# A change to a kernel

A Trainium2 kernel in raw Bass. Each change is traced through the code before it is run; then its result is given, and at the end why.

## The inputs

The reference program's inputs, by name, type and shape:

~~~text
L0_attn_x: float32 [2, 1024, 128]
L0_attn_ln_w: float32 [128]
L0_attn_ln_b: float32 [128]
L0_attn_qkv_w: float32 [384, 128]
L0_attn_qkv_b: float32 [384]
L0_attn_out_w: float32 [128, 128]
L0_attn_out_b: float32 [128]
L0_ffn_gate_w: float32 [128, 64]
L0_ffn_gate_b: float32 [64]
L0_ffn_w1: float32 [64, 128, 512]
L0_ffn_b1: float32 [64, 512]
L0_ffn_w2: float32 [64, 512, 128]
L0_ffn_b2: float32 [64, 128]
L1_attn_W_rvk: float32 [384, 128]
L1_attn_W_out: float32 [128, 128]
L1_attn_time_decay: float32 [128]
L1_attn_time_first: float32 [128]
L1_ffn_Wg: float32 [128, 8]
L1_ffn_W1: float32 [8, 128, 256]
L1_ffn_b1: float32 [8, 256]
L1_ffn_W2: float32 [8, 256, 128]
L1_ffn_b2: float32 [8, 128]
~~~

## The kernel

This version passes the check below. Parts that the changes do not touch are left out, as marked.

~~~python
from contextlib import ExitStack
import concourse.bass as bass
from concourse import mybir
ALU = mybir.AluOpType
ACT = mybir.ActivationFunctionType
AX = mybir.AxisListType.X
F32 = mybir.dt.float32
F16 = mybir.dt.float16
BF16 = mybir.dt.bfloat16
U32 = mybir.dt.uint32
I32 = mybir.dt.int32
P = 128
D = 128
# ... lines 14 to 16 left out
def build(nc, x_d, ln_w_d, ln_b_d, qkv_w_d, qkv_b_d, out_w_d, out_b_d, gate_w_d, gate_b_d, w1_d, b1_d, w2_d, b2_d,
          rvk_w_d, rout_w_d, decay_d, first_d, wg_d, mw1_d, mb1_d, mw2_d, mb2_d, out_d):
    B, N, _ = x_d.shape
    T = B * N
    NT = T // P
    CH = 4
    NC = NT // CH
    BLK = CH * P
    HEADS, HD = 16, 8
    HG = 4
    NHG = HEADS // HG
    NG = NC * NHG
    KT_TILES = N // P
    VW = 16
# ... lines 31 to 39 left out
    EARLY = N // BLK
    PBUF = 4
# ... lines 42 to 64 left out
    with ExitStack() as ctx:
        def sb(name, shape, dt=F32):
            return ctx.enter_context(nc.sbuf_tensor(name, shape, dt))
        def sem(name):
            return ctx.enter_context(nc.semaphore(name))
        RA = sb("region_a", [P, 11776])
        RB = sb("region_b", [P, 20480])
# ... lines 72 to 74 left out
        X = carve(RA, 0, 2048).rearrange("p (t d) -> p t d", d=D)
        QKA = carve(RA, 2048, 4096).rearrange("p (s t d) -> p s t d", s=2, d=D)
        KS = carve(RA, 6144, 1024, F16).rearrange("p (n w d) -> p n w d", w=4, d=HD)
        QS = carve(RA, 7168, 1024, F16).rearrange("p (n w d) -> p n w d", w=4, d=HD)
# ... lines 79 to 81 left out
        RANK = carve(RA, 0, 1536, F16).rearrange("p (k t r) -> p k t r", k=TOPK, r=CAP)
        WHO = carve(RA, 6144, 1536, F16).rearrange("p (k t e) -> p k t e", k=TOPK, e=E0)
        RW = 2816
        ring_w1 = [carve(RA, RW * i, 1024).rearrange("p (e n) -> p e n", e=2) for i in range(RING)]
        ring_w2 = [carve(RA, RW * i + 1024, 1024).rearrange("p (e c d) -> p e c d", e=2, d=D) for i in range(RING)]
# ... lines 87 to 91 left out
        MW2 = carve(RA, 2048, 2048).rearrange("p (e c d) -> p e c d", e=E1, d=D)
        KT = carve(RB, 0, 4096, F16).rearrange("p (g n) -> p g n", g=NHG)
        QT = carve(RB, 4096, 4096, F16).rearrange("p (g n) -> p g n", g=NHG)
        VA = carve(RB, 8192, 4096).rearrange("p (t h w) -> p t h w", h=HEADS, w=VW)
        PR = carve(RB, 12288, 8192).rearrange("p (a j n) -> p a j n", a=PBUF, j=HG)
        HN = carve(RB, 12288, 2048).rearrange("p (t d) -> p t d", d=D)
        XNT = carve(RB, 14336, 1024).rearrange("p (a n) -> p a n", a=2)
        HT = carve(RB, 15360, 1024).rearrange("p (a n) -> p a n", a=2)
        TMPs = [TMP, carve(RB, 16384, 1024)]
        KSs = [KS, carve(RB, 17408, 1024, F16).rearrange("p (n w d) -> p n w d", w=4, d=HD)]
        QSs = [QS, carve(RB, 18432, 1024, F16).rearrange("p (n w d) -> p n w d", w=4, d=HD)]
# ... lines 103 to 107 left out
        BASE = sb("base", [P, NT, D])
        XN = sb("xn", [P, NT, D])
        ident = sb("ident", [P, P])
        ident16 = sb("ident16", [P, P], F16)
        before = sb("before", [P, P], BF16)
        ones = sb("ones", [P, P], BF16)
        iota_e = sb("iota_e", [P, E0])
# ... lines 115 to 122 stand in the diff
        out_b = sb("out_b", [P, D])
        WG = sb("wg", [P, E1])
        MB2 = sb("mb2", [E1, D])
        ST = sb("bn", [P, NT, 6])
# ... lines 127 to 149 left out
        OH = sb("heads_out", [P, NC, CH, NHG, 32])
        OTs = sb("av_out", [P, 2, BLK])
        STG = sb("x1_rows", [P, 2560])
        HB = sb("h_rows", [P, RING, H0])
# ... lines 154 to 156 left out
        Y = MIO[:, RING * P:2 * RING * P].rearrange("p (i d) -> p i d", d=D)
        y_even, y_odd = XN[:].rearrange("p t d -> p (t d)")[:, 0:CH * TOPK * D], sb("y_rows", [P, CH * TOPK * D])[:]
        YGS = [r.rearrange("p (t k d) -> p t k d", k=TOPK, d=D) for r in (y_even, y_odd)]
        KSL = sb("k_split", [P, 1024])
        NL = sb("norms_late", [P, NC - EARLY, 128])
        def halves(words):
            return words.bitcast(F16).rearrange("p (n w d) -> p n w d", w=4, d=HD)
# ... lines 164 to 166 left out
        XN2 = carve(STG, 0, 512).rearrange("p (t d) -> p t d", d=D)
        XN2T = carve(STG, 512, 2048).rearrange("p (c n) -> p c n", c=NC)
        GTT = XN[:].rearrange("p t d -> p (t d)")[:, CH * TOPK * D:CH * TOPK * D + BLK]
        OTT = KSL[:, 0:BLK]
# ... lines 171 to 181 left out
        PP, AA, BB = (HB[:].rearrange("p i n -> p (i n)")[:, (BLK + 1) * i:(BLK + 1) * (i + 1)] for i in range(3))
        NEGW = sb("neg_w", [P, 1])
        ps = [ctx.enter_context(nc.psum_tensor(f"bank{i}", [P, 512], F32)) if i > 3 else None for i in range(8)]
        S = ctx.enter_context(nc.psum_tensor("scores", [P, HG, 512], F32))
# ... lines 186 to 194 stand in the diff
            ot_ps ot_sb x1_ps x1_sb var2_ready std2_ready xn2_ready xn2t_ps xn2t_sb lg2_ps l8_ready p8_exp g_ready
            rvk_ps kx_sb vx_sb er_sb gt_ps gt_sb d_ready d_exp combined first_combined pool_wkv rw_ready decay_exp up2 relu_done down2 acc_done fin_ps fin_sb""".split()
        s = {n: sem(n) for n in names}
        x_in = [sem(f"x_in{c}") for c in range(NC)]
# ... lines 199 to 212 left out
        def _(sp):
            for c in range(NC):
                sp.dma_start(X[:, CH * c:CH * c + CH, :], x_v[:, CH * c:CH * c + CH, :]).then_inc(x_in[c], 16)
            sp.dma_start(WL[:, 3], out_w_d).then_inc(s["w_in"], 16)
            sp.dma_start(qkv_b[:], qkv_b_d.partition_broadcast(P)).then_inc(s["c_in"], 16)
# ... lines 218 to 221 left out
            for dst, src in ((WL1[:, 0:3], rvk_w_d.rearrange("(j p) d -> p j d", p=P)), (WL1[:, 3], rout_w_d),
                             (SMALL[0:16], mb1_d.rearrange("e (c p) -> (e c) p", p=P)),
                             (SMALL[16:17], decay_d.unsqueeze(0)), (SMALL[17:18], first_d.unsqueeze(0))):
                sp.dma_start(dst, src).then_inc(s["w1_in"], 16)
            sp.wait_ge(s["xn_ready"], NC)
# ... lines 227 to 241 left out
            sp.wait_ge(s["late_split"], 2 * (NC - EARLY))
# ... lines 243 to 271 left out
        def _(pool):
            link = chain(pool, "pool_chain")
            g = nc.gpsimd
            link(g.memset(ident[:], 0.0))
            g.affine_select(out=ident[:], in_=ident[:], compare_op=ALU.not_equal, fill=1.0, base=0,
                            pattern=[[-1, P]], channel_multiplier=1).then_inc(s["const_ready"], 1)
            link(g.memset(VA, 0.0))
            g.memset(VA[:, :, :, HD:HD + 1], 1.0).then_inc(s["const_ready"], 1)
            link(g.memset(ident16[:], 0.0))
            g.affine_select(out=ident16[:], in_=ident16[:], compare_op=ALU.not_equal, fill=1.0, base=0,
# ... lines 282 to 284 left out
            g.affine_select(out=before[:], in_=before[:], compare_op=ALU.is_gt, fill=0.0, base=0,
                            pattern=[[1, P]], channel_multiplier=-1)
            g.iota(iota_e[:], [[1, E0]], base=0, channel_multiplier=0, allow_small_or_imprecise_dtypes=True)
            g.iota(TOK[:], [[P, NT]], base=0, channel_multiplier=1, allow_small_or_imprecise_dtypes=True
# ... lines 289 to 295 stand in the diff
            for c in range(EARLY):
# ... lines 297 to 310 stand in the diff
                g.tensor_tensor(BASE[:, rows, :], X[:, rows, :], XN[:, rows, :], ALU.add).then_inc(s["base_done"], 1)
            for c in range(NC):
                rows = slice(CH * c, CH * c + CH)
                pool.wait_ge(s["base_done"], NC)
                g.tensor_tensor(BASE[:, rows, :], BASE[:, rows, :], out_b[:].unsqueeze(1).to_broadcast([P, CH, D]), ALU.add
# ... lines 316 to 318 left out
            pool.wait_ge(s["late_split"], 2 * (NC - EARLY))
# ... lines 320 to 332 left out
            def combine(c):
                pool.wait_ge(gathered[c], 16 * TOPK * CH)
                chunk = slice(CH * c, CH * c + CH)
                n = (TOPK + 1) * (c - 2)
                y = YGS[c % 2]
                g.tensor_tensor(y, y, GE[:, chunk, :].unsqueeze(3).to_broadcast([P, CH, TOPK, D]), ALU.mult
                                ).then_inc(s["combined"], 1)
                for k in range(TOPK):
                    pool.wait_ge(s["combined"], n + k + 1)
                    g.tensor_tensor(BASE[:, chunk, :], BASE[:, chunk, :], y[:, :, k, :], ALU.add).then_inc(s["combined"], 1)
            def mix(c):
# ... lines 344 to 346 left out
                g.tensor_tensor(D2, KX, PP[:, 1:BLK + 1], ALU.subtract).then_inc(s["pool_wkv"], 1)
                pool.wait_ge(s["d_ready"], 4 * c + 3)
                g.tensor_tensor(F1, PP[:, 0:BLK], PM, ALU.subtract).then_inc(s["pool_wkv"], 1)
# ... lines 350 to 365 left out
            mix(2)
            mix(3)
        @block.scalar
# ... lines 369 to 375 stand in the diff
                a.activation(SD[:, CH * c:CH * c + CH], VE[:, CH * c:CH * c + CH], ACT.Sqrt).then_inc(s["std_ready"], 1)
            def deviations2(n, tiles):
                act.wait_ge(s["hvar_ready"], n)
                a.activation(RH[:, tiles], V2[:, tiles], ACT.Sqrt, bias=EPS[:]).then_inc(s["hstd_ready"], 1)
            def normed_rows(c):
                act.wait_ge(s["hscale_ready"], min(c, 2) + 1)
                for t in range(CH * c, CH * c + CH):
                    last = a.activation(HN[:, t, :], X[:, t, :], ACT.Identity, bias=NB[:, t:t + 1], scale=RH[:, t:t + 1])
                last.then_inc(s["hn_ready"], 1)
            def gate_cols(c):
                act.wait_ge(s["xnt_ps"], c + 1)
                if c >= 2:
                    act.wait_ge(s["lg_ps"], c - 1)
                a.activation(XNT[:, c % 2], ps[c % 2][:], ACT.Copy).then_inc(s["xnt_sb"], 1)
# ... lines 390 to 399 stand in the diff
                             QKA[:, :, CH * c:CH * c + CH, :].rearrange("p s t d -> p s (t d)"), ACT.Square).then_inc(s["sq_ready"], 1)
# ... lines 401 to 415 stand in the diff
            deviations(2)
            normed_rows(0)
# ... lines 418 to 450 stand in the diff
                for h in range(2):
# ... lines 452 to 457 stand in the diff
                                 ).then_inc(s["exp_done"], 1)
            def gelus(G):
                for i in range(RING):
                    act.wait_ge(s["htr_sb"], RING * G + (i + 1))
                    a.activation(HTS[:, i], HTS[:, i], ACT.Gelu).then_inc(s["gelu_done"], 1)
            def sqrt2(c):
                act.wait_ge(s["var2_ready"], c - 1)
                a.activation(SD[:, 0:CH], MV[:, 0:CH, 1], ACT.Sqrt).then_inc(s["std2_ready"], 1)
            def before_norm(c):
# ... lines 467 to 473 stand in the diff
            def keys(c):
                if c:
                    act.wait_ge(s["rw_ready"], c)
                act.wait_ge(s["rvk_ps"], 3 * c + 1)
                a.activation(KX, ps[6][:], ACT.Copy).then_inc(s["kx_sb"], 1)
# ... lines 479 to 481 left out
            def values_in(c):
                act.wait_ge(s["rvk_ps"], 3 * c + 2)
                a.activation(VX, ps[5][:], ACT.Copy).then_inc(s["vx_sb"], 1)
# ... lines 485 to 487 left out
            def gates_cols(c):
                act.wait_ge(s["gt_ps"], c + 1)
                a.activation(GTT[0:E1], ps[5][0:E1], ACT.Copy).then_inc(s["gt_sb"], 1)
# ... lines 491 to 500 left out
            def relus(c, e):
                for k in range(HC1):
# ... lines 503 to 506 left out
                    a.activation(HS[:, e % 2, k], ps[2 * (e % 2) + k][:], ACT.Relu, bias=COL[:, HC1 * e + k:HC1 * e + k + 1]
# ... lines 508 to 547 left out
        def _(dve):
            link = chain(dve, "dve_chain")
            v = nc.vector
            def variances(c):
# ... lines 552 to 558 left out
                v.tensor_scalar(VE[:, CH * c:CH * c + CH], MV[:, CH * c:CH * c + CH, 1], LN_EPS, None, ALU.add).then_inc(s["var_ready"], 1)
            def normalise(c):
                dve.wait_ge(s["std_ready"], c + 1)
# ... lines 562 to 564 left out
                last.then_inc(s["xn_ready"], 1)
            def variances2(tiles):
                link(v.tensor_tensor(V2[:, tiles], MV[:, tiles, 1], RS[:, tiles], ALU.mult))
                v.tensor_tensor(V2[:, tiles], V2[:, tiles], RS[:, tiles], ALU.mult).then_inc(s["hvar_ready"], 1)
            def scales2(n, tiles):
                dve.wait_ge(s["hstd_ready"], n)
                link(v.reciprocal(RH[:, tiles], RH[:, tiles]))
                link(v.tensor_tensor(RH[:, tiles], RH[:, tiles], RS[:, tiles], ALU.mult))
                v.scalar_tensor_tensor(NB[:, tiles], MV[:, tiles, 0], -1.0, RH[:, tiles], ALU.mult, ALU.mult).then_inc(s["hscale_ready"], 1)
# ... lines 574 to 577 left out
            variances2(slice(0, CH))
            variances(2)
            scales2(1, slice(0, CH))
            normalise(1)
            variances2(slice(CH, 2 * CH))
            variances(3)
            scales2(2, slice(CH, 2 * CH))
            normalise(2)
            normalise(3)
            variances2(slice(2 * CH, NT))
            scales2(3, slice(2 * CH, NT))
            def square_sums(c):
# ... lines 590 to 604 stand in the diff
            def split_cols(c, dst, bank, ready, done):
                dve.wait_ge(s[ready], c + 1)
                v.tensor_copy(dst[:, :, BLK * c:BLK * c + BLK], S[:, bank:bank + 2].rearrange("p b n -> p (b n)").bitcast(F16)
                              .rearrange("p (g n) -> p g n", g=NHG)).then_inc(s[done], 1)
            def keys_cols(c):
# ... lines 610 to 615 stand in the diff
                v.reciprocal(NS[:], NS[:]).then_inc(s["inv_ready"], 1)
                dve.wait_ge(s["inv_ready"], c + 1)
                ka = QKA[:, 1, CH * c:CH * c + CH, :].rearrange("p t (h d) -> p (t h) d", d=HD)
                v.tensor_tensor(ka, ka, NS[:, 64:128].unsqueeze(2).to_broadcast([P, CH * HEADS, HD]), ALU.mult).then_inc(s["kn_ready"], 1)
            def low_keys(c):
                dve.wait_ge(s["hi_k"], c + 1)
                k = KSs[c % 2]
                ka = QKA[:, 1, CH * c:CH * c + CH, :].rearrange("p t (h d) -> p (t h) d", d=HD)
                v.tensor_tensor(k[:, :, 1:4:2, :], ka.unsqueeze(2).to_broadcast([P, CH * HEADS, 2, HD]), k[:, :, 0:4:2, :],
                                ALU.subtract).then_inc(s["lo_k"], 1)
            projected(0)
            projected(1)
            square_sums(0)
            projected(2)
# ... lines 630 to 645 stand in the diff
                link(v.tensor_scalar(NL[:], NL[:], NORM_EPS, None, ALU.max))
                link(v.reciprocal(NL[:], NL[:]))
            def late_split(c, si):
                n = CH * HEADS
                parts = {1: (late_k[c - EARLY], slice(0, 4, 2), slice(1, 4, 2)), 0: (late_q[c - EARLY], slice(0, 2), slice(2, 4))}
                dst, hi, lo = parts[si]
                x = QKA[:, si, CH * c:CH * c + CH, :].rearrange("p t (h d) -> p (t h) d", d=HD)
                inv = NL[:, c - EARLY, 64 * si:64 * si + 64].unsqueeze(2).to_broadcast([P, n, HD])
                link(v.tensor_tensor(x, x, inv, ALU.mult))
                x2 = x.unsqueeze(2).to_broadcast([P, n, 2, HD])
                link(v.tensor_copy(dst[:, :, hi, :], x2))
                v.tensor_tensor(dst[:, :, lo, :], x2, dst[:, :, hi, :], ALU.subtract).then_inc(s["late_split"], 1)
            def late_cols(i, c):
                dve.wait_ge(s["late_ps"], i + 1)
                dst = (QT if i % 2 else KT)[:, :, BLK * c:BLK * c + BLK]
                for h in range(2):
                    last = v.tensor_copy(dst[:, 2 * h:2 * h + 2, :], ps[5 + h][:].bitcast(F16).rearrange("p (g n) -> p g n", g=2))
                last.then_inc(s["late_sb"], 1)
            def evacuate(g):
                dve.wait_ge(s["av_done"], KT_TILES * (g + 1))
# ... lines 666 to 668 left out
            def divide(g):
# ... lines 670 to 672 left out
                link(v.reciprocal(sums, o[:, :, :, HD]))
                for t in range(CH):
                    last = v.tensor_tensor(OH[:, g // NHG, t, g % NHG, :].rearrange("p (j d) -> p j d", d=HD), o[:, t, :, 0:HD],
                                           sums[:, t, :].unsqueeze(2).to_broadcast([P, HG, HD]), ALU.mult)
                last.then_inc(s["ep_used"], 1)
# ... lines 678 to 690 stand in the diff
            for k in range(TOPK):
                last = v.tensor_tensor(EQ[:, k], iota_e[:].unsqueeze(1).to_broadcast([P, NT, E0]),
                                       IXF[:, :, k:k + 1].to_broadcast([P, NT, E0]), ALU.is_equal)
            link(last)
            link(v.tensor_tensor(MH[:], EQ[:, 0], EQ[:, 1], ALU.add))
            link(v.tensor_tensor(MH[:], MH[:], EQ[:, 2], ALU.add))
            link(v.memset(MPRE[:, 0, :], 0.0))
            for t in range(1, NT):
                last = v.tensor_tensor(MPRE[:, t, :], MPRE[:, t - 1, :], MH[:, t - 1, :], ALU.add)
# ... lines 700 to 703 left out
            link(v.tensor_reduce(GS[:], GE[:], AX, ALU.add))
            link(v.reciprocal(GS[:], GS[:]))
            link(v.tensor_tensor(GE[:], GE[:], GS[:].unsqueeze(2).to_broadcast([P, NT, TOPK]), ALU.mult))
            def slots():
# ... lines 708 to 710 left out
                for k in range(TOPK):
                    for h in range(2):
                        rows = slice(NT // 2 * h, NT // 2 * (h + 1))
                        last = v.tensor_tensor(tmp[:, rows, :], ps[5 + h][:].rearrange("p (t e) -> p t e", e=E0), EQ[:, k, rows, :], ALU.mult)
                    link(last)
                    link(v.tensor_reduce(POS[:, k, :], tmp, AX, ALU.add))
# ... lines 717 to 719 left out
                link(v.scalar_tensor_tensor(SLF[:], ix, float(CAP), SLF[:], ALU.mult, ALU.add))
                v.tensor_copy(SLG[:], SLF[:]).then_inc(s["ranked"], 1)
            def slot_hots():
                dve.wait_ge(s["ranked"], 1)
                for k in range(TOPK):
                    v.tensor_tensor(RANK[:, k], iota_e[:, 0:CAP].unsqueeze(1).to_broadcast([P, NT, CAP]),
                                    POS[:, k, :].unsqueeze(2).to_broadcast([P, NT, CAP]), ALU.is_equal)
                    v.tensor_tensor(WHO[:, k], EQ[:, k], TOK[:].unsqueeze(2).to_broadcast([P, NT, E0]), ALU.mult)
# ... lines 728 to 746 left out
            def moe_cols(G, i):
# ... lines 748 to 751 left out
                v.tensor_tensor(HTS[:, i].rearrange("p (c e n) -> p c e n", c=HC0, n=CAP), ps[5 + i % 2][:].rearrange("p (c e n) -> p c e n", c=HC0, n=CAP),
                                b1_cols[:, :, first:first + 2].unsqueeze(3).to_broadcast([P, HC0, 2, CAP]), ALU.add).then_inc(s["htr_sb"], 1)
            def moe_y(G):
# ... lines 755 to 758 left out
                v.tensor_tensor(Y, ps[7][:].rearrange("p (i d) -> p i d", d=D), ring_b2, ALU.add).then_inc(s["y_sb"], 1)
            def combine(c):
# ... lines 761 to 763 left out
                for k in range(TOPK):
                    for t in range(CH * c, CH * c + CH):
                        last = v.scalar_tensor_tensor(BASE[:, t, :], YGS[c % 2][:, t - CH * c, k, :], GE[:, t, k:k + 1], BASE[:, t, :], ALU.mult, ALU.add)
# ... lines 767 to 770 left out
            def x1_norm(c):
                chunk = slice(CH * c, CH * c + CH)
# ... lines 773 to 776 left out
                v.tensor_tensor(xs, xs, ps[5][:].rearrange("p (t d) -> p t d", d=D), ALU.add).then_inc(s["x1_sb"], 1)
# ... lines 778 to 784 left out
                if c >= 2:
                    v.tensor_scalar(MV[:, 0:CH, 1], MV[:, 0:CH, 1], LN_EPS, None, ALU.add).then_inc(s["var2_ready"], 1)
            def inverse_root():
                link(v.tensor_scalar(VN[:], MV[:, 0:CH, 1], LN_EPS, None, ALU.add))
                link(v.tensor_scalar(YN[:].bitcast(U32), VN[:].bitcast(U32), 1, None, ALU.logical_shift_right))
                link(v.tensor_scalar(YN[:].bitcast(I32), YN[:].bitcast(I32), -1.0, 1597463007.0, ALU.mult, ALU.add))
                for i in range(3):
                    link(v.scalar_tensor_tensor(TN[:], YN[:], -0.5, YN[:], ALU.mult, ALU.mult))
                    link(v.tensor_tensor(TN[:], TN[:], VN[:], ALU.mult))
                    link(v.scalar_tensor_tensor(YN[:] if i < 2 else RS[:, 0:CH], TN[:], 1.5, YN[:], ALU.add, ALU.mult))
# ... lines 795 to 802 left out
                for t in range(CH):
                    last = v.tensor_scalar(XN2[:, t, :], BASE[:, CH * c + t, :], MV[:, t, 0:1], RS[:, t:t + 1], ALU.subtract, ALU.mult)
                last.then_inc(s["xn2_ready"], 1)
            def attention_rows(c):
# ... lines 807 to 813 stand in the diff
            def keys(c):
                dve.wait_ge(s["rvk_ps"], 3 * c + 1)
                v.tensor_copy(KX, ps[6][:]).then_inc(s["kx_sb"], 1)
# ... lines 817 to 822 left out
            def gates_in(c):
# ... lines 824 to 826 left out
                v.tensor_tensor(L8[:], lg, S4[:].unsqueeze(2).to_broadcast([P, CH, E1]), ALU.subtract).then_inc(s["l8_ready"], 1)
            def gates(c):
                dve.wait_ge(s["p8_exp"], c + 1)
                link(v.tensor_reduce(S4[:], P8[:], AX, ALU.add))
                link(v.reciprocal(S4[:], S4[:]))
                link(v.tensor_tensor(P8[:], P8[:], S4[:].unsqueeze(2).to_broadcast([P, CH, E1]), ALU.mult))
# ... lines 833 to 840 left out
                iota = iota_e[:, 0:E1].unsqueeze(1).to_broadcast([P, CH, E1])
                v.tensor_tensor(g8, iota, I8F[:, :, 0:1].to_broadcast([P, CH, E1]), ALU.is_equal)
                link(v.tensor_tensor(L8[:], iota, I8F[:, :, 1:2].to_broadcast([P, CH, E1]), ALU.is_equal))
                link(v.tensor_tensor(g8, g8, L8[:], ALU.add))
                v.tensor_tensor(g8, g8, P8[:], ALU.mult).then_inc(s["g_ready"], 1)
            def time_mix(c):
                scan = v.tensor_tensor_scan
                dve.wait_ge(s["kx_sb"], c + 1)
                for st, first in ((PP, NEG_BIG), (AA, 0.0), (BB, 0.0)):
                    if (c * BLK) % N == 0:
                        last = v.memset(st[:, 0:1], first)
                    else:
                        last = v.tensor_copy(st[:, 0:1], st[:, BLK:BLK + 1])
                link(last)
                now, new = slice(0, BLK), slice(1, BLK + 1)
                scan(PP[:, new], NEGW[:].to_broadcast([P, BLK]), KX, PP[:, 0:1], ALU.add, ALU.max).then_inc(s["d_ready"], 1)
                dve.wait_ge(s["d_ready"], 4 * c + 1)
                v.scalar_tensor_tensor(D1, PP[:, now], NEGW[:], PP[:, new], ALU.add, ALU.subtract).then_inc(s["d_ready"], 1)
            def time_mix_first(c):
                now = slice(0, BLK)
                v.scalar_tensor_tensor(PM, KX, FIRST, PP[:, now], ALU.add, ALU.max).then_inc(s["d_ready"], 1)
                dve.wait_ge(s["d_ready"], 4 * c + 3)
                v.scalar_tensor_tensor(F2, KX, FIRST, PM, ALU.add, ALU.subtract).then_inc(s["d_ready"], 1)
# ... lines 864 to 894 left out
            def mixed(c):
                dve.wait_ge(s["fin_ps"], c + 1)
                xs = BASE[:, CH * c:CH * c + CH, :]
                v.tensor_tensor(xs, xs, ps[6][:].rearrange("p (t d) -> p t d", d=D), ALU.add).then_inc(s["fin_sb"], 1)
# ... lines 899 to 1016 left out
        def _(pe):
            mm, tr = nc.tensor.matmul, nc.tensor.transpose
            def turn(src, c, bank, ready, done, freed):
                pe.wait_ge(s[ready], c + 1)
                if c >= 2:
                    pe.wait_ge(s[freed], c - 1)
                for j in range(CH):
                    last = tr(ps[bank][:, P * j:P * j + P], src[:, CH * c + j, :], ident[:])
                last.then_inc(s[done], 1)
            def turn_xn(c):
                turn(XN, c, c % 2, "xn_ready", "xnt_ps", "xnt_sb")
            def turn_hn(c):
# ... lines 1029 to 1040 stand in the diff
                for j in range(CH):
                    last = mm(ps[7][:, P * j:P * j + P], XNT[:, c % 2, P * j:P * j + P], gate_w[:].rearrange("p h e -> p (h e)"), start=True, stop=True)
# ... lines 1043 to 1050 stand in the diff
            turn_hn(0)
            turn_xn(1)
            pe.wait_ge(s["wt_sb"], 2)
            pe.wait_ge(s["c_in"], 80)
            for c in range(NC):
                if 1 <= c < NC - 1:
                    turn_hn(c + 1)
                project(c)
                if c == 0:
                    turn_hn(1)
# ... lines 1061 to 1067 stand in the diff
            tr(ps[5][:, 0:18], SMALL[:], ident[0:18, 0:18]).then_inc(s["wt_ps"], 1)
            pe.wait_ge(s["const_ready"], 3)
# ... lines 1070 to 1076 stand in the diff
                        pe.wait_ge(s[freed], c)
                    cols = src.rearrange("p (t g j) w d -> p t g (j w d)", t=CH, g=NHG)
                    for g in range(NHG):
                        dst = S[:, bank + g // 2].bitcast(F16).rearrange("p (g t n) -> p g t n", g=2, t=CH)
# ... lines 1081 to 1086 stand in the diff
                    pe.wait_ge(s["late_sb"], i)
                    pe.wait_ge(s["slot_ready"], 1)
                else:
                    pe.wait_ge(s["ranked"], 1)
                cols = (late_q if i % 2 else late_k)[i // 2].rearrange("p (t g j) w d -> p t g (j w d)", t=CH, g=NHG)
                for g in range(NHG):
                    dst = ps[5 + g // 2][:].bitcast(F16).rearrange("p (g t n) -> p g t n", g=2, t=CH)
                    for t in range(CH):
                        last = tr(dst[:, g % 2, t, :], cols[:, t, g, :], ident16[:])
                last.then_inc(s["late_ps"], 1)
            def scores(n, h, first=False):
                g, st = n // KT_TILES, n % KT_TILES
                c, hg = g // NHG, g % NHG
                keys = slice(N * (c * BLK // N) + P * st, N * (c * BLK // N) + P * st + P)
                if not first:
                    pe.wait_ge(s["exp_done"], 2 * n + (h - 1))
                for j in (2 * h, 2 * h + 1):
                    head = slice(32 * j, 32 * j + 32)
                    last = mm(S[:, j], KT[head, hg, keys], QT[head, hg, BLK * c:BLK * c + BLK], start=True, stop=True)
                last.then_inc(s["qk_ready"], 1)
            def values(n, half):
                g, st = n // KT_TILES, n % KT_TILES
                tile = KT_TILES * (g // NHG * BLK // N) + st
# ... lines 1110 to 1113 left out
                cols = slice(BLK // 2 * half, BLK // 2 * (half + 1))
                for j in range(HG):
                    last = mm(AV[32 * j:32 * j + VW, cols], VA[:, tile, HG * (g % NHG) + j, :], PR[:, st % PBUF, j, cols],
                              start=(st == 0 and half == 0), stop=(st == KT_TILES - 1), skip_group_check=True)
                if half:
                    last.then_inc(s["av_done"], 1)
            def tokens_out(g, y=0):
# ... lines 1121 to 1123 left out
                for t in range(CH):
                    last = tr(ps[7][:, P * t:P * t + P], OTs[:, 1 - g % 2, P * t:P * t + P], ident[:])
                last.then_inc(s["ep_ps"], 1)
            def slots_in(G):
# ... lines 1128 to 1133 left out
                for i in range(RING):
                    last = tr(ps[5][:, P * i:P * i + P], ring_in[i], ident[:])
                last.then_inc(s["bt_ps"], 1)
            def up(G, i):
# ... lines 1138 to 1143 left out
                for e in range(2):
                    last = mm(ps[5 + i % 2][CAP * e:CAP * e + CAP, :], BT[:, P * i + CAP * e:P * i + CAP * e + CAP], ring_w1[i][:, e, :],
                              start=True, stop=True)
                last.then_inc(s["up_done"], 1)
            def hidden(G, i):
# ... lines 1149 to 1153 left out
                cols = HB[:, i].rearrange("p (m c) -> p c m", c=HC0)
                for c in range(HC0):
                    last = tr(ps[5 + i % 2][:, P * c:P * c + P], cols[:, c, :], ident[:])
                last.then_inc(s["htr_ps"], 1)
            def down(G, n, pairs):
                pe.wait_ge(s["ep_used"], tokens_issued(n))
                for i in pairs:
                    pe.wait_ge(s["gelu_done"], RING * G + (i + 1))
                    pe.wait_ge(ring_in_b[i], 16 * G + 16)
                    for c in range(HC0):
                        for e in range(2):
                            last = mm(ps[7][CAP * e:CAP * e + CAP, D * i:D * i + D],
                                      HTS[:, i, P * c + CAP * e:P * c + CAP * e + CAP], ring_w2[i][:, e, c, :],
                                      start=(c == 0), stop=(c == HC0 - 1), skip_group_check=True)
                if RING - 1 in pairs:
# ... lines 1169 to 1174 stand in the diff
                    last = mm(ps[5 + h][:], ones[:], MPRE[:, rows, :].rearrange("p t e -> p (t e)"), start=False, stop=True)
                last.then_inc(s["count_ready"], 1)
            def invert():
                pe.wait_ge(s["slots_ready"], 1)
                pe.wait_ge(s["late_sb"], 1)
                for k in range(TOPK):
                    for t in range(NT):
                        for odd in range(2):
                            last = mm(ps[6][CAP * odd:CAP * odd + CAP, 0:NPAIR], RANK[:, k, t, :], WHO[:, k, t, odd:E0:2],
                                      start=(k == 0 and t == 0), stop=(k == TOPK - 1 and t == NT - 1), skip_group_check=True)
                last.then_inc(s["inverted"], 1)
            def shifts():
                pe.wait_ge(s["b1_in"], 16)
                pe.wait_ge(s["late_sb"], 2 * (NC - EARLY))
                for c in range(HC0):
                    last = tr(ps[5][:, E0 * c:E0 * c + E0], b1_rows[:, c, :], ident[0:E0, 0:E0])
                last.then_inc(s["b1_ps"], 1)
            def attention_cols(c):
                pe.wait_ge(s["ep_used"], NHG * (c + 1))
                if c:
                    pe.wait_ge(s["er_sb"], c)
                for t in range(CH):
                    last = tr(ps[6][:, P * t:P * t + P], OH[:, c, t].rearrange("p g w -> p (g w)"), ident[:])
                last.then_inc(s["ot_ps"], 1)
            def attention_out(c):
                pe.wait_ge(s["ot_sb"], c + 1)
                if c:
                    pe.wait_ge(s["gt_sb"], c)
                for t in range(CH):
                    last = mm(ps[5][:, P * t:P * t + P], OTT[:, P * t:P * t + P], WT[:, 3, :], start=True, stop=True)
                last.then_inc(s["x1_ps"], 1)
            def normed(c):
# ... lines 1207 to 1209 left out
                for t in range(CH):
                    last = tr(ps[6][:, P * t:P * t + P], XN2[:, t, :], ident[:])
                last.then_inc(s["xn2t_ps"], 1)
            def rvk(c, j, bank):
                mm(ps[bank][:], WT[:, j, :], XN2T[:, c, :], start=True, stop=True).then_inc(s["rvk_ps"], 1)
# ... lines 1215 to 1234 left out
            def finish(c):
# ... lines 1236 to 1240 left out
                for t in range(CH):
                    cols = slice(P * t, P * t + P)
                    mm(ps[6][:, cols], RWT[c % 2][:, cols], WT[:, 7, :], start=(t == 0), stop=False, skip_group_check=True)
                for t in range(CH):
                    cols = slice(P * t, P * t + P)
                    last = mm(ps[6][:, cols], GTT[0:E1, cols], MB2[:], start=False, stop=True, skip_group_check=True)
                last.then_inc(s["fin_ps"], 1)
            def tile(n):
                g, st = divmod(n, KT_TILES)
# ... lines 1250 to 1278 left out
                    hidden(G, 3)
                    if G + 1 < ROUNDS:
                        slots_in(G + 1)
            pe.wait_ge(s["kt_sb"], EARLY)
# ... lines 1283 to 1296 stand in the diff
                    late_turn(0)
                if n == 22:
                    invert()
                if n in (25, 27, 29):
# ... lines 1301 to 1327 left out
            def up2(c, e):
                for k in range(HC1):
# ... lines 1330 to 1332 left out
                    mm(ps[2 * (e % 2) + k][:], MW1[:, e, P * k:P * k + P], XN2T[:, c, :], start=True, stop=True).then_inc(s["up2"], 1)
# ... lines 1334 to 1389 left out
~~~

## The check

Each version is built for the chip and then run in the instruction-level simulator with its race detector on. The run must end, and the outputs must be finite and agree with the reference within bounds. A version can fail by a data race, a semaphore race, a deadlock, NaN or inf, wrong values, a read of memory that it has not written, or a refusal by the build. The simulator fills memory that was never written with NaN and refuses most reads of bytes that still belong to an earlier tile.

## Change 1, to the kernel above

~~~diff
--- before.py
+++ after.py
@@ -115,8 +115,8 @@
         WL = TMP[:, 0:4 * P].rearrange("p (j n) -> p j n", n=P)
         WT = sb("w_cols", [P, 8, P])
         SMALL = sb("small_rows", [18, P])
-        LN_ROWS = sb("ln_rows", [2, P])
-        COL = sb("small_cols", [P, 20])
+        LN_ROWS = sb("ln_rows", [3, P])
+        COL = sb("small_cols", [P, 21])
         qkv_b = sb("qkv_b", [P, 3 * D])
         gate_w = sb("gate_w", [P, 2, E0])
         gate_b = sb("gate_b", [P, E0])
@@ -186,9 +186,9 @@
         for i in range(4):
             ps[i] = S[:, i]
         AV = ps[4]
-        DECAY, FIRST, LNW, LNB = (COL[:, 16 + i:17 + i] for i in range(4))
+        DECAY, FIRST, LNW, LNB, VB = (COL[:, 16 + i:17 + i] for i in range(5))
         names = """w_in c_in l1_in mw_in y_out const_ready xn_out base_done pool_chain dve_chain
-            var_ready std_ready xn_ready hvar_ready hstd_ready hscale_ready hn_ready w1_in wt_ps wt_sb xnt_ps xnt_sb hnt_ps ht_sb qkv_ps qkv_sb lg_ps lg_sb
+            var_ready std_ready xn_ready hvar_ready hstd_ready hscale_ready hn_ready w1_in wt_ps wt_sb xnt_ps xnt_sb hnt_ps ht_sb qkv_ps qkv_sb v_ps v_sb lg_ps lg_sb
             sq_ready nq_ready ns_ready inv_ready kn_ready qn_ready hi_k hi_q lo_k lo_q kt_ps qt_ps kt_sb qt_sb late_in late_sq late_std late_split late_ps late_sb
             qk_ready exp_done av_done a_evac ep_ps ep_used top_ready gexp_ready mask_ready count_ready slots_ready
             ranked inverted slot_ready b1_in b1_ps b1_sb b2_in bt_ps bt_sb up_done h_sb gelu_done htr_ps htr_sb down_done y_sb
@@ -289,7 +289,7 @@
                    ).then_inc(s["const_ready"], 1)
             pool.wait_ge(s["c_in"], 80)
             def late_squares(c):
-                pool.wait_ge(s["qkv_sb"], CH * (c + 1))
+                pool.wait_ge(s["qkv_sb"], 2 * (c + 1))
                 pool.wait_ge(s["nq_ready"], c % 2 + 1)
                 qk = QKA[:, :, CH * c:CH * c + CH, :].rearrange("p s t d -> p s (t d)")
                 g.tensor_tensor(TMPs[c % 2].rearrange("p (s n) -> p s n", s=2), qk, qk, ALU.mult).then_inc(s["late_in"], 1)
@@ -297,14 +297,13 @@
                 qa = QKA[:, 0, CH * c:CH * c + CH, :].rearrange("p t (h d) -> p (t h) d", d=HD)
                 pool.wait_ge(s["inv_ready"], c + 1)
                 g.tensor_tensor(qa, qa, NS[:, 0:64].unsqueeze(2).to_broadcast([P, CH * HEADS, HD]), ALU.mult).then_inc(s["qn_ready"], 1)
-                if c == EARLY - 1:
-                    late_squares(NC - 1)
                 pool.wait_ge(s["hi_q"], c + 1)
                 qs = QSs[c % 2]
                 g.tensor_tensor(qs[:, :, 2:4, :], qa.unsqueeze(2).to_broadcast([P, CH * HEADS, 2, HD]), qs[:, :, 0:2, :],
                                 ALU.subtract).then_inc(s["lo_q"], 1)
                 if c == 0:
                     late_squares(EARLY)
+                    late_squares(NC - 1)
             pool.wait_ge(s["xn_ready"], NC)
             for c in range(NC):
                 rows = slice(CH * c, CH * c + CH)
@@ -369,7 +368,8 @@
         def _(act):
             a = nc.scalar
             for dst, src in ((WL[:, 0:3], qkv_w_d.rearrange("(j p) d -> p j d", p=P)),
-                             (LN_ROWS[0:1], ln_w_d.unsqueeze(0)), (LN_ROWS[1:2], ln_b_d.unsqueeze(0))):
+                             (LN_ROWS[0:1], ln_w_d.unsqueeze(0)), (LN_ROWS[1:2], ln_b_d.unsqueeze(0)),
+                             (LN_ROWS[2:3], qkv_b_d[2 * D:3 * D].unsqueeze(0))):
                 act.dma_start(dst, src).then_inc(s["w_in"], 16)
             def deviations(c):
                 act.wait_ge(s["var_ready"], c + 1)
@@ -390,10 +390,14 @@
             def qkv_cols(c):
                 act.wait_ge(s["hnt_ps"], c + 1)
                 if c >= 2:
-                    act.wait_ge(s["qkv_ps"], CH * (c - 1))
+                    act.wait_ge(s["v_ps"], c - 1)
                 a.activation(HT[:, c % 2], ps[2 + c % 2][:], ACT.Identity, bias=LNB, scale=LNW).then_inc(s["ht_sb"], 1)
+            def value_rows(c):
+                act.wait_ge(s["v_ps"], c + 1)
+                a.activation(VA[:, CH * c:CH * c + CH, :, 0:HD].rearrange("p t h d -> p (t h) d"),
+                             ps[6][:].rearrange("p (n d) -> p n d", d=HD), ACT.Copy).then_inc(s["v_sb"], 1)
             def squares(c):
-                act.wait_ge(s["qkv_sb"], CH * (c + 1))
+                act.wait_ge(s["qkv_sb"], 2 * (c + 1))
                 if c >= 2:
                     act.wait_ge(s["nq_ready"], c - 1)
                 a.activation(TMPs[c % 2].rearrange("p (s n) -> p s n", s=2),
@@ -401,15 +405,14 @@
             def norms(c):
                 act.wait_ge(s["nq_ready"], c + 1)
                 a.activation(NS[:], NQ[:], ACT.Sqrt).then_inc(s["ns_ready"], 1)
-            def high_halves(c):
-                for si, dst, where, ready, done in ((1, KSs[c % 2], slice(0, 4, 2), "kn_ready", "hi_k"),
-                                                    (0, QSs[c % 2], slice(0, 2), "qn_ready", "hi_q")):
-                    act.wait_ge(s[ready], c + 1)
-                    if c >= 2:
-                        act.wait_ge(s["kt_ps" if si else "qt_ps"], c - 1)
-                    src = QKA[:, si, CH * c:CH * c + CH, :].rearrange("p t (h d) -> p (t h) d", d=HD)
-                    a.activation(dst[:, :, where, :], src.unsqueeze(2).to_broadcast([P, CH * HEADS, 2, HD]), ACT.Copy
-                                 ).then_inc(s[done], 1)
+            def high_keys(c):
+                act.wait_ge(s["kn_ready"], c + 1)
+                src = QKA[:, 1, CH * c:CH * c + CH, :].rearrange("p t (h d) -> p (t h) d", d=HD)
+                a.activation(KSs[c][:, :, 0:4:2, :], src.unsqueeze(2).to_broadcast([P, CH * HEADS, 2, HD]), ACT.Copy).then_inc(s["hi_k"], 1)
+            def high_queries(c):
+                act.wait_ge(s["qn_ready"], c + 1)
+                src = QKA[:, 0, CH * c:CH * c + CH, :].rearrange("p t (h d) -> p (t h) d", d=HD)
+                a.activation(QSs[c][:, :, 0:2, :], src.unsqueeze(2).to_broadcast([P, CH * HEADS, 2, HD]), ACT.Copy).then_inc(s["hi_q"], 1)
             deviations(0)
             deviations(1)
             deviations2(1, slice(0, CH))
@@ -418,33 +421,39 @@
             deviations2(2, slice(CH, 2 * CH))
             deviations(3)
             gate_cols(0)
-            for i, (dst, bank, n) in enumerate(((COL[:, 18:20], 6, 2), (WT[:, 0:4].rearrange("p j n -> p (j n)"), 4, 512))):
+            for i, (dst, bank, n) in enumerate(((COL[:, 18:21], 6, 3), (WT[:, 0:4].rearrange("p j n -> p (j n)"), 4, 512))):
                 act.wait_ge(s["wt_ps"], i + 1)
                 a.activation(dst, ps[bank][:, 0:n], ACT.Copy).then_inc(s["wt_sb"], 1)
             act.wait_ge(s["wt_sb"], 1)
+            act.wait_ge(s["const_ready"], 2)
             qkv_cols(0)
             normed_rows(1)
             deviations2(3, slice(2 * CH, NT))
+            value_rows(0)
             gate_cols(1)
             normed_rows(2)
             qkv_cols(1)
             normed_rows(3)
+            value_rows(1)
+            qkv_cols(2)
             squares(0)
             gate_cols(2)
-            qkv_cols(2)
+            value_rows(2)
             norms(0)
             gate_cols(3)
             squares(1)
             qkv_cols(3)
-            for c in range(EARLY):
-                high_halves(c)
-                if c + 1 < EARLY:
-                    norms(c + 1)
-            act.wait_ge(s["late_sq"], NC - EARLY)
-            a.activation(NL[:], NL[:], ACT.Sqrt).then_inc(s["late_std"], 1)
+            value_rows(3)
+            high_keys(0)
+            high_queries(0)
+            norms(1)
             for i, (dst, bank, n) in enumerate(((WT[:, 4:8].rearrange("p j n -> p (j n)"), 4, 512), (COL[:, 0:18], 5, 18))):
                 act.wait_ge(s["wt_ps"], i + 3)
                 a.activation(dst, ps[bank][:, 0:n], ACT.Copy).then_inc(s["wt_sb"], 1)
+            high_keys(1)
+            act.wait_ge(s["late_sq"], NC - EARLY)
+            a.activation(NL[:], NL[:], ACT.Sqrt).then_inc(s["late_std"], 1)
+            high_queries(1)
             act.wait_ge(s["wt_sb"], 4)
             a.activation(WDEC[:], DECAY, ACT.Exp).then_inc(s["decay_exp"], 1)
             def exps(n, between=None):
@@ -452,6 +461,8 @@
                     if h and between is not None:
                         gelus(between)
                     act.wait_ge(s["qk_ready"], 2 * n + (h + 1))
+                    if n == PBUF - 1 and h == 0:
+                        act.wait_ge(s["qt_ps"], EARLY)
                     if n >= PBUF and h == 0:
                         act.wait_ge(s["av_done"], n - (PBUF - 1))
                     a.activation(PR[:, n % PBUF, 2 * h:2 * h + 2, :], S[:, 2 * h:2 * h + 2, :], ACT.Exp, scale=SCALE
@@ -467,7 +478,7 @@
                 act.wait_ge(s["ot_ps"], c + 1)
                 if c:
                     act.wait_ge(s["x1_ps"], c)
-                a.activation(OTT, ps[6][:], ACT.Copy).then_inc(s["ot_sb"], 1)
+                a.activation(OTT, ps[6][:], ACT.Identity, bias=VB).then_inc(s["ot_sb"], 1)
             def after_norm(c):
                 act.wait_ge(s["xn2t_ps"], c + 1)
                 a.activation(XN2T[:, c], ps[6][:], ACT.Copy).then_inc(s["xn2t_sb"], 1)
@@ -590,15 +601,13 @@
                 dve.wait_ge(s["sq_ready"], c + 1)
                 v.tensor_reduce(NQ[:], TMPs[c % 2].rearrange("p (n d) -> p n d", d=HD), AX, ALU.add).then_inc(s["nq_ready"], 1)
             dve.wait_ge(s["c_in"], 80)
-            dve.wait_ge(s["const_ready"], 2)
             def projected(c):
-                for t in range(CH * c, CH * c + CH):
-                    dve.wait_ge(s["qkv_ps"], t + 1)
-                    q = ps[4 + t % 3]
-                    v.tensor_tensor(QKA[:, :, t, :], q[:, 0:2 * D].rearrange("p (s d) -> p s d", s=2),
-                                    qkv_b[:, 0:2 * D].rearrange("p (s d) -> p s d", s=2), ALU.add)
-                    v.tensor_tensor(VA[:, t, :, 0:HD], q[:, 2 * D:3 * D].rearrange("p (h d) -> p h d", d=HD),
-                                    qkv_b[:, 2 * D:3 * D].rearrange("p (h d) -> p h d", d=HD), ALU.add).then_inc(s["qkv_sb"], 1)
+                for u in range(2):
+                    rows = slice(CH * c + 2 * u, CH * c + 2 * u + 2)
+                    dve.wait_ge(s["qkv_ps"], 2 * c + u + 1)
+                    v.tensor_tensor(QKA[:, :, rows, :], ps[4 + u][:].rearrange("p (t s d) -> p s t d", t=2, s=2),
+                                    qkv_b[:, 0:2 * D].rearrange("p (s d) -> p s d", s=2).unsqueeze(2).to_broadcast([P, 2, 2, D]), ALU.add
+                                    ).then_inc(s["qkv_sb"], 1)
                 dve.wait_ge(s["lg_ps"], c + 1)
                 v.tensor_tensor(LG[:, CH * c:CH * c + CH, :], ps[7][:].rearrange("p (t n) -> p t n", n=P)[:, :, 0:E0],
                                 gate_b[:].unsqueeze(1).to_broadcast([P, CH, E0]), ALU.add).then_inc(s["lg_sb"], 1)
@@ -610,6 +619,12 @@
                 split_cols(c, KT, 0, "kt_ps", "kt_sb")
             def queries_cols(c):
                 split_cols(c, QT, 2, "qt_ps", "qt_sb")
+            def next_queries():
+                dve.wait_ge(s["qt_ps"], 2)
+                dst = QT[:, :, BLK:2 * BLK]
+                for h in range(2):
+                    last = v.tensor_copy(dst[:, 2 * h:2 * h + 2, :], ps[5 + h][:].bitcast(F16).rearrange("p (g n) -> p g n", g=2))
+                last.then_inc(s["qt_sb"], 1)
             def unit_length(c):
                 dve.wait_ge(s["ns_ready"], c + 1)
                 link(v.tensor_scalar(NS[:], NS[:], NORM_EPS, None, ALU.max))
@@ -630,16 +645,16 @@
             unit_length(0)
             square_sums(1)
             projected(3)
+            low_keys(0)
+            unit_length(1)
             def late_sums(c):
                 dve.wait_ge(s["late_in"], c - EARLY + 1)
                 v.tensor_reduce(NL[:, c - EARLY, :], TMPs[c % 2].rearrange("p (n d) -> p n d", d=HD), AX, ALU.add).then_inc(s["late_sq"], 1)
-            low_keys(0)
-            unit_length(1)
             keys_cols(0)
             queries_cols(0)
-            low_keys(1)
             late_sums(2)
             late_sums(3)
+            low_keys(1)
             keys_cols(1)
             def late_lengths():
                 dve.wait_ge(s["late_std"], 1)
@@ -678,13 +693,13 @@
             dve.wait_ge(s["kt_sb"], EARLY)
             dve.wait_ge(s["qt_sb"], 1)
             dve.wait_ge(s["const_ready"], 3)
-            queries_cols(1)
             for t in range(NT):
                 last = v.max(MX[:, t, :], LG[:, t, :])
             link(last)
             for t in range(NT):
                 last = v.max_index(IX[:, t, :], MX[:, t, :], LG[:, t, :])
             link(last)
+            next_queries()
             v.tensor_tensor(GE[:], MX[:, :, 0:TOPK], MX[:, :, 0:1].to_broadcast([P, NT, TOPK]), ALU.subtract
                             ).then_inc(s["top_ready"], 1)
             link(v.tensor_copy(IXF[:], IX[:, :, 0:TOPK]))
@@ -807,7 +822,7 @@
                 dve.wait_ge(s["ot_ps"], c + 1)
                 if c:
                     dve.wait_ge(s["x1_ps"], c)
-                v.tensor_copy(OTT, ps[6][:]).then_inc(s["ot_sb"], 1)
+                v.tensor_scalar(OTT, ps[6][:], VB, None, ALU.add).then_inc(s["ot_sb"], 1)
             def normed_cols(c):
                 dve.wait_ge(s["xn2t_ps"], c + 1)
                 v.tensor_copy(XN2T[:, c], ps[6][:]).then_inc(s["xn2t_sb"], 1)
@@ -1029,12 +1044,18 @@
                 turn(HN, c, 2 + c % 2, "hn_ready", "hnt_ps", "ht_sb")
             def project(c):
                 pe.wait_ge(s["ht_sb"], c + 1)
+                for u in range(2):
+                    if c:
+                        pe.wait_ge(s["qkv_sb"], 2 * (c - 1) + u + 1)
+                    for j in (2 * u, 2 * u + 1):
+                        last = mm(ps[4 + u][:, 2 * D * (j % 2):2 * D * (j % 2) + 2 * D], HT[:, c % 2, P * j:P * j + P],
+                                  WT[:, 0:2].rearrange("p j n -> p (j n)"), start=True, stop=True)
+                    last.then_inc(s["qkv_ps"], 1)
+                if c:
+                    pe.wait_ge(s["v_sb"], c)
                 for j in range(CH):
-                    t = CH * c + j
-                    if t >= 3:
-                        pe.wait_ge(s["qkv_sb"], t - 2)
-                    mm(ps[4 + t % 3][:, 0:3 * D], HT[:, c % 2, P * j:P * j + P], WT[:, 0:3].rearrange("p j n -> p (j n)"),
-                       start=True, stop=True).then_inc(s["qkv_ps"], 1)
+                    last = mm(ps[6][:, D * j:D * j + D], HT[:, c % 2, P * j:P * j + P], WT[:, 2, :], start=True, stop=True)
+                last.then_inc(s["v_ps"], 1)
                 pe.wait_ge(s["xnt_sb"], c + 1)
                 if c:
                     pe.wait_ge(s["lg_sb"], c)
@@ -1043,8 +1064,8 @@
                 last.then_inc(s["lg_ps"], 1)
             pe.wait_ge(s["const_ready"], 1)
             turn_xn(0)
-            pe.wait_ge(s["w_in"], 16 * 4)
-            tr(ps[6][:, 0:2], LN_ROWS[:], ident[0:2, 0:2]).then_inc(s["wt_ps"], 1)
+            pe.wait_ge(s["w_in"], 16 * 5)
+            tr(ps[6][:, 0:3], LN_ROWS[:], ident[0:3, 0:3]).then_inc(s["wt_ps"], 1)
             for j in range(4):
                 last = tr(ps[4][:, P * j:P * j + P], WL[:, j, :], ident[:])
             last.then_inc(s["wt_ps"], 1)
@@ -1061,7 +1082,8 @@
                 if c + 2 < NC:
                     turn_xn(c + 2)
             pe.wait_ge(s["w1_in"], 16 * 5)
-            pe.wait_ge(s["qkv_sb"], NT)
+            pe.wait_ge(s["qkv_sb"], 2 * NC)
+            pe.wait_ge(s["v_sb"], NC)
             for j in range(4):
                 last = tr(ps[4][:, P * j:P * j + P], WL1[:, j, :], ident[:])
             last.then_inc(s["wt_ps"], 1)
@@ -1070,7 +1092,7 @@
             pe.wait_ge(s["ht_sb"], NC)
             for c in range(EARLY):
                 for src, bank, hi, lo, done, freed in ((KSs[c % 2], 0, "hi_k", "lo_k", "kt_ps", "kt_sb"),
-                                                       (QSs[c % 2], 2, "hi_q", "lo_q", "qt_ps", "qt_sb")):
+                                                       (QSs[c % 2], 2, "hi_q", "lo_q", "qt_ps", "qt_sb"))[:2 - c]:
                     pe.wait_ge(s[hi], c + 1)
                     pe.wait_ge(s[lo], c + 1)
                     if c:
@@ -1081,6 +1103,16 @@
                         for t in range(CH):
                             last = tr(dst[:, g % 2, t, :], cols[:, t, g, :], ident16[:])
                     last.then_inc(s[done], 1)
+            def next_queries():
+                pe.wait_ge(s["hi_q"], 2)
+                pe.wait_ge(s["lo_q"], 2)
+                pe.wait_ge(s["wt_sb"], 4)
+                cols = QSs[1].rearrange("p (t g j) w d -> p t g (j w d)", t=CH, g=NHG)
+                for g in range(NHG):
+                    dst = ps[5 + g // 2][:].bitcast(F16).rearrange("p (g t n) -> p g t n", g=2, t=CH)
+                    for t in range(CH):
+                        last = tr(dst[:, g % 2, t, :], cols[:, t, g, :], ident16[:])
+                last.then_inc(s["qt_ps"], 1)
             def late_turn(i):
                 pe.wait_ge(s["late_split"], i + 1)
                 if i:
@@ -1169,6 +1201,7 @@
                     last.then_inc(s["down_done"], 1)
             def counts():
                 pe.wait_ge(s["mask_ready"], 1)
+                pe.wait_ge(s["qt_sb"], EARLY)
                 for h in range(2):
                     rows = slice(NT // 2 * h, NT // 2 * (h + 1))
                     mm(ps[5 + h][:], before[:], MH[:, rows, :].rearrange("p t e -> p (t e)"), start=True, stop=False)
@@ -1283,14 +1316,17 @@
             pe.wait_ge(s["qt_sb"], 1)
             pe.wait_ge(s["lg_sb"], NC)
             scores(0, 0, first=True)
-            pe.wait_ge(s["qt_sb"], EARLY)
             scores(0, 1, first=True)
             scores(1, 0)
             pe.wait_ge(s["l1_in"], 32)
             for n in range(TILES):
                 if n == MOE_FROM:
                     pe.wait_ge(s["late_sb"], 2 * (NC - EARLY))
+                if n + 2 == NHG * KT_TILES:
+                    pe.wait_ge(s["qt_sb"], EARLY)
                 tile(n)
+                if n == 0:
+                    next_queries()
                 if n == 9:
                     counts()
                 if n == 17:
~~~

### Trace

1. The hunks, in order.
- `LN_ROWS` grows to 3 rows and `COL` to 21 columns; `VB` is `COL[:, 20:21]`; new semaphores `v_ps`, `v_sb`.
- Pool: `late_squares` waits `qkv_sb >= 2(c+1)`; `late_squares(3)` moves into trip c=0.
- ACT: a fifth `w_in` DMA; `qkv_cols` waits `v_ps`; new `value_rows` (ps[6] to VA); `high_halves` is split; new order; `exps` gains a `qt_ps` wait; `OTT` gets `bias=VB`.
- DVE: `projected` reads ps[4+u] once per pair of tiles; `next_queries` reads ps[5], ps[6]; `late_sums` go before `low_keys(1)`; `OTT` adds VB.
- PE: `project` writes ps[4], ps[5], ps[6]; `w_in` wait 80; second query turn moves to `next_queries` after `tile(0)`; `qt_sb` waits move.

2. Constants. X holds 2048 words, so NT=16 and NC=4. `late_squares(EARLY)` beside `late_sums(2)` gives EARLY=2, N=1024, KT_TILES=8, NHG*KT_TILES=32.

3. Counts. `w_in`: one SP DMA and four ACT DMAs give 80, as waited. `qkv_ps` and `qkv_sb` take 2 per chunk, 8 in all, and `2 * NC` is 8. In `project(1)`, u=0 waits `qkv_sb >= 1`, the read of ps[4] in chunk 0; c=3, u=1 waits 6, the read of ps[5] in chunk 2. `v_sb >= c` frees ps[6]. For `project(0)`, `wt_sb >= 2` covers the copies out of ps[6] and ps[4]. These agree.

4. Operands. Each QK matmul writes 256 columns of one bank with `start=True, stop=True`; nothing accumulates, so clearing bits loses no data. The DVE add has one PSUM input and three free dims on each operand. The `(t h)` merge of VA has t step 256 = 16 × 16, so it collapses. VB is written by the copy to `COL[:, 18:21]`, and ACT waits `wt_sb >= 1`. DVE reaches its VB read after `ot_ps`, far downstream of PE's `wt_sb >= 2`. Softmax weights sum to 1, so adding the bias after the division is the same value, and OTT's partition is the feature h*8+d. The memset of VA is covered by ACT's new `const_ready >= 2`.

5. HT reuse. `qkv_cols(2)` waits `v_ps >= 1`, the last matmul of `project(0)` that reads `HT[:, 0]`. The Trainium skill ("TensorE: Matmul & The Clock Gate") states that matmuls finish in program order, so the QK matmuls are done as well.

6. Can the new order block? ACT `qkv_cols(2)` needs `turn_hn(2)`, which PE issues before `project(1)` and which needs `normed_rows(2)`, already issued. PE `turn_xn(2)` needs `xnt_sb >= 1`, `turn_xn(3)` needs `gate_cols(1)`; both come early. `project(2)` needs `v_sb >= 2` and `gate_cols(2)`, both before `value_rows(2)`. Pool `late_squares(3)` needs `nq_ready >= 2` and `qkv_sb >= 8`, issued on DVE before `low_keys(0)`. DVE `unit_length(1)` needs `norms(1)`, which follows `high_queries(0)` and, through `qn_ready >= 1`, the first multiply of pool trip 0. ACT's WT copies need PE past `w1_in`, `qkv_sb >= 8`, `v_sb >= 4`. `exps(3)` needs `qt_ps >= 2`, issued after `tile(0)`, and needing only `hi_q`, `lo_q`, `wt_sb`. No cycle appears in the printed lines.

7. PR slot 3 is words 18432 to 20480 of RB, over `QSs[1]`. The new wait at `n == PBUF - 1` on `qt_ps >= 2` puts that exp after PE's reads. Slot 2, words 16384 to 18432, covers `TMPs[1]` and `KSs[1]`: DVE's `late_sums(3)` precedes `keys_cols(1)`, whose `kt_sb` 2 PE awaits before any score. Both slots are covered.

8. ps[5] and ps[6] in `next_queries`. `wt_sb >= 4` covers the copy out of ps[5]; `v_sb >= NC` covers ps[6]; `counts` waits `qt_sb >= 2` before overwriting. `QT[:, :, BLK:2*BLK]` is first read at n=32, and `tile(30)` is preceded by `qt_sb >= 2`. Banks S[:, 2:4] are freed for `scores(0, 1)` by `qt_sb >= 1`. The body of `tile` is left out.

9. `norms(1)` overwrites NS. Is the pool read of `NS[:, 0:64]` done? `high_queries(0)` waits `qn_ready >= 1` just before it, and `high_keys(0)` waits `kn_ready >= 1`. That orders it.

10. `late_squares(3)` writes `TMPs[1]` after `nq_ready >= 2`, the reduce that read it. `late_squares(2)` writes TMP, and `WL = TMP[:, 0:4*P]` was consumed long before. WL1's carve is left out; its transposes precede `late_squares(2)` through no printed line in either version, so nothing is claimed about it.

11. `late_in` now has two increments back to back on Pool, with only already-met or DVE waits between. DVE waits 1, then 2. Both come from one engine, and the two outputs are separate buffers with the same partition split per core, so each core finishes `late_squares(2)` first.

12. `wt_sb` and the COL copy. `NL` Sqrt waits `late_sq >= 2`; `WDEC` waits `wt_sb >= 4`. The WT copy writes `WT[:, 4:8]` only, while `project` reads `WT[:, 0:3]`. No overlap.

13. ACT and DVE on shared banks. `value_rows` reads ps[6] while DVE reads ps[4], ps[5], ps[7]: different banks. ACT's copies from ps[4] and ps[5] follow `wt_ps` 3 and 4, which PE issues after `qkv_sb >= 8`. The transpose of SMALL into ps[5] falls under that wait too.

14. Removed waits. The `c >= 2` waits of `high_halves` never fired with EARLY=2. DVE's `const_ready >= 2` guarded VA, which DVE no longer writes. The early `qt_sb >= EARLY` on PE also implied that Pool had finished `lo_q` 2 and ACT `hi_q` 2 before the tile loop. Do the exps now meet those? `exps(0)` to `exps(2)` write words 12288 to 18432, over HN, XNT, HT, `TMPs[1]`, `KSs[1]`; Pool's trip 1 touches `QSs[1]`, QKA and NS only. ACT's `high_queries(1)` precedes the exps in its queue and writes slot 3's bytes, closed by step 7.

15. DVE `next_queries` sits after `kt_sb >= 2` and `qt_sb >= 1` waits, so the two `qt_sb` increments are ordered. It writes QT columns 512 to 1024 while PE reads columns 0 to 512. Later writes of WHO over KS and QS (RA 6144 on) follow `kt_ps` and `qt_ps` waits on DVE. `late_split` on `QKA[:, 0]` chunks 2 and 3 follows `late_sums`, which waited for Pool's reads.

16. Weighing. No printed line leads to a certain fault. The riskiest new access is the exp into PR slot 3 over `QSs[1]`, closed by `act.wait_ge(s["qt_ps"], EARLY)`; next is `next_queries` in ps[5] and ps[6], closed by `wt_sb >= 4`, `v_sb >= NC` and the wait in `counts`. The remaining risk is a race on aliased buffers whose carves are left out. The forecast is a pass.

Verdict before the run: it passes the check (chance of passing: 66 in 100).

### Result

The version passed the check. It also gave the right result on a Trainium2 chip.

## Why change 1 passed

A near version failed with a data race:

~~~text
PsumBankConflict: PSUM bank conflict (core 0): DVE READ(bank4) and the earlier Activation READ(bank4) both use PSUM bank 0, partitions 0-31, and nothing orders them: the earlier instruction is Activation instruction #24 and engine DVE is only synchronized with Activation instructions through #23.
Prior Instruction I-633 : ACT Activation wait:S[qkv_ps]>=1 out=[dt.float32@region_b_set+8192:[[20480, 128], [16, 16], [1, 8]]] in=[dt.float32@bank4_set+256:[[512, 128], [1, 128]], 0, 1, 0] func=ActivationFunctionType.Copy  update:S[v_sb]++1
[cut]
~~~

From that version to this one (the hunks that bear on the fault; 3 others are left out):

~~~diff
--- before.py
+++ after.py
@@ -391,13 +391,12 @@
                 act.wait_ge(s["hnt_ps"], c + 1)
                 if c >= 2:
-                    act.wait_ge(s["qkv_ps"], CH * (c - 1))
+                    act.wait_ge(s["v_ps"], c - 1)
                 a.activation(HT[:, c % 2], ps[2 + c % 2][:], ACT.Identity, bias=LNB, scale=LNW).then_inc(s["ht_sb"], 1)
             def value_rows(c):
-                for t in range(CH * c, CH * c + CH):
-                    act.wait_ge(s["qkv_ps"], t + 1)
-                    a.activation(VA[:, t, :, 0:HD], ps[4 + t % 3][:, 2 * D:3 * D].rearrange("p (h d) -> p h d", d=HD), ACT.Copy
-                                 ).then_inc(s["v_sb"], 1)
+                act.wait_ge(s["v_ps"], c + 1)
+                a.activation(VA[:, CH * c:CH * c + CH, :, 0:HD].rearrange("p t h d -> p (t h) d"),
+                             ps[6][:].rearrange("p (n d) -> p n d", d=HD), ACT.Copy).then_inc(s["v_sb"], 1)
             def squares(c):
-                act.wait_ge(s["qkv_sb"], CH * (c + 1))
+                act.wait_ge(s["qkv_sb"], 2 * (c + 1))
                 if c >= 2:
                     act.wait_ge(s["nq_ready"], c - 1)
@@ -604,9 +603,10 @@
             dve.wait_ge(s["c_in"], 80)
             def projected(c):
-                for t in range(CH * c, CH * c + CH):
-                    dve.wait_ge(s["qkv_ps"], t + 1)
-                    q = ps[4 + t % 3]
-                    v.tensor_tensor(QKA[:, :, t, :], q[:, 0:2 * D].rearrange("p (s d) -> p s d", s=2),
-                                    qkv_b[:, 0:2 * D].rearrange("p (s d) -> p s d", s=2), ALU.add).then_inc(s["qkv_sb"], 1)
+                for u in range(2):
+                    rows = slice(CH * c + 2 * u, CH * c + 2 * u + 2)
+                    dve.wait_ge(s["qkv_ps"], 2 * c + u + 1)
+                    v.tensor_tensor(QKA[:, :, rows, :], ps[4 + u][:].rearrange("p (t s d) -> p s t d", t=2, s=2),
+                                    qkv_b[:, 0:2 * D].rearrange("p (s d) -> p s d", s=2).unsqueeze(2).to_broadcast([P, 2, 2, D]), ALU.add
+                                    ).then_inc(s["qkv_sb"], 1)
                 dve.wait_ge(s["lg_ps"], c + 1)
                 v.tensor_tensor(LG[:, CH * c:CH * c + CH, :], ps[7][:].rearrange("p (t n) -> p t n", n=P)[:, :, 0:E0],
@@ -1045,11 +1045,16 @@
             def project(c):
                 pe.wait_ge(s["ht_sb"], c + 1)
+                for u in range(2):
+                    if c:
+                        pe.wait_ge(s["qkv_sb"], 2 * (c - 1) + u + 1)
+                    for j in (2 * u, 2 * u + 1):
+                        last = mm(ps[4 + u][:, 2 * D * (j % 2):2 * D * (j % 2) + 2 * D], HT[:, c % 2, P * j:P * j + P],
+                                  WT[:, 0:2].rearrange("p j n -> p (j n)"), start=True, stop=True)
+                    last.then_inc(s["qkv_ps"], 1)
+                if c:
+                    pe.wait_ge(s["v_sb"], c)
                 for j in range(CH):
-                    t = CH * c + j
-                    if t >= 3:
-                        pe.wait_ge(s["qkv_sb"], t - 2)
-                        pe.wait_ge(s["v_sb"], t - 2)
-                    mm(ps[4 + t % 3][:, 0:3 * D], HT[:, c % 2, P * j:P * j + P], WT[:, 0:3].rearrange("p j n -> p (j n)"),
-                       start=True, stop=True).then_inc(s["qkv_ps"], 1)
+                    last = mm(ps[6][:, D * j:D * j + D], HT[:, c % 2, P * j:P * j + P], WT[:, 2, :], start=True, stop=True)
+                last.then_inc(s["v_ps"], 1)
                 pe.wait_ge(s["xnt_sb"], c + 1)
                 if c:
~~~

The fragile place is the evacuation of the QKV projection, now shared by two engines. In the kernel before the change, DVE alone read both parts of `ps[4 + t % 3]`, so no second engine read the projection there.

The near version moved the V part to ACT but kept one bank. `value_rows` read `ps[4 + t % 3][:, 2 * D:3 * D]` and `projected` read `q[:, 0:2 * D]`, both released by `qkv_ps >= t + 1` and not ordered with each other. The message shows this. I-633 is the ACT Copy with `wait:S[qkv_ps]>=1`, reading `bank4` at offset 256, which is `2 * D`. The DVE read of `bank4` is likely the add in `projected` at t = 0.

The rule comes from the Trainium skill, "PSUM — Partial Sum Buffer": two engines on one bank and quadrant at once collide, even two readers on disjoint columns. The message agrees.

This version separates the banks. `mm(ps[6][:, D * j:D * j + D], ...)` puts V where only `value_rows` reads it, after `v_ps >= c + 1`. Q and K go to `ps[4 + u]`, read by DVE after `qkv_ps >= 2 * c + u + 1`. PE rewrites them only after `v_sb >= c` and `qkv_sb >= 2 * (c - 1) + u + 1`.

The trace in hindsight. The forecast was right. Step 13 decided it, placing ACT on ps[6] and DVE on ps[4], ps[5] and ps[7]; step 3 supplied the waits that free ps[4], ps[5] and ps[6]. 

Step 16 ranked the exp into PR slot 3 as the riskiest access and omitted the bank split, where the near version failed. No version with the second query turn in `next_queries` and without the `qt_ps` wait in `exps` is shown here.

Steps 7, 14 and 15 took word offsets through `carve`, whose body is left out. Step 8 rested on the unprinted body of `tile`, step 10 on WL1's carve, step 15 on unprinted call order. The pass settles those doubts, and the one on aliased buffers, for the race detector; the chip run also gave the right result.

To carry over. When a change splits the evacuation of one matmul output between ACT and DVE, check that the two engines read different PSUM banks or are ordered by a semaphore. Disjoint columns of one bank and quadrant do not protect two readers.
